# A change to a kernel

A Trainium2 kernel in raw Bass. Each change is traced through the code before it is run; then its result is given, and at the end why.

## The inputs

From the reference program:

~~~python
kernel_name = 'mk_adaln_ffn_d2_seqx_r8_ae1ce8'
~~~

The reference program's inputs, by name, type and shape:

~~~text
x: float32 [64, 32, 512]
cond_128: float32 [64, 128]
fside_S_0: float32 [32]
L0_cond_W0: float32 [128, 128]
L0_cond_b0: float32 [128]
L0_cond_W1: float32 [128, 128]
L0_cond_b1: float32 [128]
L0_cond_W2: float32 [128, 8]
L0_cond_b2: float32 [8]
L0_cond_weight: float32 [8, 32, 32, 1]
L0_cond_bias_k: float32 [8, 32]
L0_ffn_gate_q: int32 [1376, 512]
L0_ffn_gate_scale: float32 [1376]
L0_ffn_gate_A: float32 [512, 32]
L0_ffn_gate_B: float32 [32, 1376]
L0_ffn_up_q: int32 [1376, 512]
L0_ffn_up_scale: float32 [1376]
L0_ffn_up_A: float32 [512, 32]
L0_ffn_up_B: float32 [32, 1376]
L0_ffn_down_q: int32 [512, 1376]
L0_ffn_down_scale: float32 [512]
L0_ffn_down_A: float32 [1376, 32]
L0_ffn_down_B: float32 [32, 512]
L1_cond_weight: float32 [32, 8, 9]
L1_cond_c_weight: float32 [32, 128]
L1_ffn_weight: float32 [512, 512]
~~~

## The kernel

This version passes the check below. Parts that the changes do not touch are left out, as marked.

~~~python
from contextlib import ExitStack
from concourse import mybir
F32 = mybir.dt.float32
F32R = mybir.dt.float32r
BF16 = mybir.dt.bfloat16
I32 = mybir.dt.int32
ACT = mybir.ActivationFunctionType
ALU = mybir.AluOpType
AX_X = mybir.AxisListType.X
P = 128
B, S, H = 64, 32, 512
TOKENS = B * S
I = 1376
R = 32
EXPERTS = 8
TAPS, PAD = 9, 4
CONV_GROUPS = 4
Q_ZERO, Q_STEP, LR_SCALE = 7.5, 0.005, 0.02
FP8_MAX, AMAX_MIN = 448.0, 1e-12
HC = H // P
IC = -(-I // P)
GROUPS = TOKENS // P
GB = P // S
TILE = 512
TILES = TOKENS // TILE
TG = TILE // P
PHASES = H // P
SHIFTS = 3
Q = 2 * GB
# ... lines 30 to 37 stand in the diff
XMAX, WMAX = PHASES * GROUPS, PHASES * GROUPS + 2
W_SPREAD = 5
W_EACH = 3
W_STEPS = 4
ROUND_SCALE, ROUND_MIN = 2.0 ** 20, 1.5 * 2.0 ** 14
COND_WIDTHS = (B, P, P, EXPERTS, 1, 1, EXPERTS)
COND_AT = tuple(sum(COND_WIDTHS[:n]) for n in range(len(COND_WIDTHS)))
COND_COLS = sum(COND_WIDTHS)
OB = P // S
def width(ic):
# ... lines 48 to 54 stand in the diff
        def sem(name):
            return ctx.enter_context(nc.semaphore(name))
        ps = ctx.enter_context(nc.psum_tensor("ps", [P, 8, 512], F32))
        x_nat = sb("x_nat", [P, GROUPS, H], F32)
        conv_wt = sb("conv_wt", [P, SHIFTS, 2, P], F32R)
        ctx_rhs = sb("ctx_rhs", [P, GB, S], F32R)
        ctx_pick = sb("ctx_pick", [P, GROUPS], F32R)
        stage = sb("stage", [P, 2, H], F32R)
        diag = sb("diag", [P, P], F32)
        ident = sb("ident", [P, P], F32)
        ones = sb("ones", [P, P], F32)
        y_buf = sb("y_buf", [P, 2, H], F32)
        small = sb("small", [P, 9], F32)
        amax = sb("amax", [P, WMAX + HC], F32)
        x1_hi = sb("x1_hi", [P, HC, TILE], F32R)
        x1_lo = sb("x1_lo", [P, HC, TILE], F32R)
        down_w = sb("down_w", [P, IC, H], F32R)
        gate_b4 = sb("gate_b4", [P, I], F32R)
        up_b4 = sb("up_b4", [P, I], F32R)
        down_b4 = sb("down_b4", [P, H], F32R)
        lr_a_w = sb("lr_a_w", [P, HC, 2, 2, R], F32R)
        down_a_w = sb("down_a_w", [P, IC, 2, R], F32R)
        down_sb = sb("down_sb", [P, H], F32)
        agg_b = sb("agg_b", [P, TOKENS], F32)
        mix = sb("mix", [P, GROUPS, P], F32)
        a_buf = sb("a_buf", [P, 2, TILE], F32)
        b_buf = sb("b_buf", [P, 2, TILE], F32)
        sel = sb("sel", [P, P], F32R)
# ... lines 83 to 88 left out
        up_w = sb("up_w", [P, HC * I], F32R, phase1)
        h_hi = sb("h_hi", [P, IC, TILE], F32R, phase1)
        h_lo = sb("h_lo", [P, IC, TILE], F32R, phase1)
        phase1.close()
        early = ExitStack()
        pad_gate = sb("pad_gate", [P, 2 * HC * I], F32, early)
        cond_in_sb = sb("cond_in_sb", [P, COND_COLS], F32, early)
        h0 = sb("h0", [P, B], F32, early)
        h1 = sb("h1", [P, B], F32, early)
        logits = sb("logits", [B, EXPERTS], F32, early)
# ... lines 99 to 114 stand in the diff
        stage_up_b = sb("stage_up_b", [P, I], F32, early)
        stage_down_b = sb("stage_down_b", [P, H], F32, early)
        stage_down_a = sb("stage_down_a", [P, IC, R], F32, early)
        stage_conv = sb("stage_conv", [P, SHIFTS, P], F32, early)
        early.close()
        cond_sb, w0_sb, w1_sb, w2_sb, b0_sb, b1_sb, b2_sb = (
            cond_in_sb[0:rows, COND_AT[n]:COND_AT[n] + COND_WIDTHS[n]]
            for n, rows in enumerate((P, P, P, P, P, P, B)))
# ... lines 123 to 133 left out
        xt = [t[:] for t in xt_own] + [
            t[:].rearrange("p c t -> p (c t)")[:, 0:Q * (P + 2)].rearrange("p (q n) -> p q n", q=Q)
            for t in (x1_hi, x1_lo)]
# ... lines 137 to 139 left out
        ffn_f = mix[:].rearrange("p g q -> p (g q)")
        ffn_q = agg_b[:, 0:TOKENS // 2].bitcast(BF16)
        w_abs16 = agg_b[:, TOKENS // 2:TOKENS // 2 + H // 2].bitcast(BF16)
        w_m16 = agg_b[:, TOKENS // 2 + H // 2:TOKENS // 2 + H].bitcast(BF16)
# ... lines 144 to 149 stand in the diff
        scale_in = sem("scale_in")
        down_in = sem("down_in")
        conv_in = sem("conv_in")
        q_in = [sem(f"q_in{n}") for n in range(RING)]
        ffn_in = sem("ffn_in")
        out_done = [sem(f"out_done{n}") for n in range(2)]
        const_set = sem("const_set")
        mix_zero = sem("mix_zero")
        h0_mm, h0_act = sem("h0_mm"), sem("h0_act")
        h1_mm, h1_act = sem("h1_mm"), sem("h1_act")
        logit_mm = sem("logit_mm")
        soft = sem("soft")
# ... lines 162 to 171 stand in the diff
        scale_ready = sem("scale_ready")
        lra_hi, lra_ready = sem("lra_hi"), sem("lra_ready")
        lrb_hi, lrb_ready = sem("lrb_hi"), sem("lrb_ready")
        down_hi, down_ready = sem("down_hi"), sem("down_ready")
        conv_hi, conv_ready = sem("conv_hi"), sem("conv_ready")
        cond_mm = sem("cond_mm")
        xs_ready = sem("xs_ready")
        x1_hi_ready, x1_lo_ready = sem("x1_hi_ready"), sem("x1_lo_ready")
        p_mm, p_hi_ready, p_lo_ready = sem("p_mm"), sem("p_hi_ready"), sem("p_lo_ready")
        sel_mm, t4_hi_ready, t4_lo_ready = sem("sel_mm"), sem("t4_hi_ready"), sem("t4_lo_ready")
        q_mm, l_mm = sem("q_mm"), sem("l_mm")
        ag_ready, au_ready = sem("ag_ready"), sem("au_ready")
# ... lines 184 to 211 left out
        def slot_width(n):
            kind, ic = slots[n]
# ... lines 214 to 216 left out
        def slot_dram(n):
            kind, ic = slots[n]
            a = {"gate": gate_q, "up": up_q, "down": down_q}[kind]
            return a[:, H * ic:H * ic + slot_width(n)]
        def slot_weights(n):
            kind, ic = slots[n]
            w = {"gate": gate_w[:], "up": up_w[:], "down": down_w[:].rearrange("p c n -> p (c n)")}[kind]
            return w[:, H * ic:H * ic + slot_width(n)]
        def bank(ic, n):
            return 4 * (ic % 2) + n
        split_buf = [a_buf[:, 1, :], b_buf[:, 1, :], a_buf[:, 0, :], b_buf[:, 0, :]]
        pa = [h_hi[:, IC - 2, :], h_lo[:, IC - 2, :]]
        high_rows, low_rows = (slice(0, 64), slice(64, P)), (slice(64, P), slice(0, 64))
        t4 = [h_hi[:, IC - 1, :], h_lo[:, IC - 1, :]]
        steps = [(sum(STEPS[:n]), k) for n, k in enumerate(STEPS)]
        def by_chunk(ap, k):
            return ap[:, 0:k * H].rearrange("p (c q) -> p c q", c=HC)
        def conv_out(g, part):
            banks = ps[:, 2 * (g % 2):2 * (g % 2) + 2, :].rearrange("p k (b m n) -> p (k b) m n", b=2, m=2)
            return banks[:, :, part, :]
        def plain(ap):
# ... lines 238 to 253 stand in the diff
            sp.dma_start(cond_in_sb[:], cond_pack).then_inc(cond_in, 16)
# ... lines 255 to 273 stand in the diff
                load_slot(n)
            sp.dma_start(down_sb[:], down_s).then_inc(down_in, 16)
            sp.dma_start(stage_down_a[:].rearrange("p c r -> p (c r)"), down_a).then_inc(down_in, 16)
            sp.dma_start(stage_down_b[:], down_b).then_inc(down_in, 16)
            sp.dma_start(stage_conv[:].rearrange("p s n -> p (s n)"), conv_w).then_inc(conv_in, 16)
# ... lines 279 to 285 stand in the diff
                load_slot(n)
            sp.wait_ge(q_ready, 3 * IC)
            for t in range(2, TILES):
                sp.dma_start(x_nat[:, t * TG:(t + 1) * TG, :], x_tile(x, t)).then_inc(x_in[t], 16)
            def store(g):
                sp.wait_ge(stage_hi_ready, g + 1)
                sp.wait_ge(stage_lo_ready, g + 1)
                sp.dma_start(turned[g].rearrange("m p h -> p m h"), plain(stage[:])).then_inc(stored, 16)
            def load(g):
                sp.wait_ge(stored, 16 * (g + 1))
                if g < XT:
                    sp.wait_ge(q_mm, 2 * TILES * IC)
                    sp.wait_ge(xt_zero, XT)
                else:
                    sp.wait_ge(conv_mm, g - XT + 1)
# ... lines 301 to 303 left out
            for g in range((TILES - 1) * TG):
                if g == (TILES - 1) * TG - 1:
                    sp.wait_ge(cond_mm, TILES * HC)
                    sp.dma_start(ffn_f, ffn_w).then_inc(ffn_in, 16)
# ... lines 308 to 317 left out
            for n, (g, k) in enumerate(steps):
                sp.wait_ge(o_ready, n + 1)
                sp.dma_start(out[g * P:(g + k) * P, :].rearrange("(k p) h -> p k h", p=P),
                             o_buf[:, n % 2, 0:k * H].rearrange("p (k h) -> p k h", k=k)).then_inc(out_done[n % 2], 16)
            for n in range(2):
                sp.wait_ge(out_done[n], 16 * len(range(n, len(steps), 2)))
        @block.tensor
        def _(pe):
            mm = nc.tensor.matmul
# ... lines 327 to 329 left out
            pe.wait_ge(const_set, 1)
            keep_clock(WARM[0])
            pe.wait_ge(cond_in, 16)
            mm(ps[:, 0, 0:B], w0_sb, cond_sb, start=True, stop=True).then_inc(h0_mm, 1)
            keep_clock(WARM[1])
            pe.wait_ge(h0_act, 1)
            mm(ps[:, 1, 0:B], w1_sb, h0[:], start=True, stop=True).then_inc(h1_mm, 1)
            keep_clock(WARM[2])
            pe.wait_ge(h1_act, 1)
# ... lines 339 to 362 stand in the diff
                pe.wait_ge(pd_hi_ready, t + 1)
                pe.wait_ge(pd_lo_ready, t + 1)
                mm(ps[:, 7, :], sel[:], pd[:], start=True, stop=True).then_inc(seld_mm, 1)
            def down_low_rank(t, j):
# ... lines 367 to 369 left out
                mm(ps[:, 6 + j % 2, :], t4d[:, j * P:(j + 1) * P], down_b4[:],
                   start=True, stop=True).then_inc(down_l_mm, 1)
            def down(t, j):
                if j == 0:
                    pe.wait_ge(u_ready, t * IC + IC - 1)
                    if t == 0:
                        pe.wait_ge(down_ready, 1)
                if j >= 2:
                    pe.wait_ge(y_ready, t * TG + j - 1)
                for ic in range(IC):
# ... lines 380 to 388 left out
                    for part in (h_hi, h_lo):
                        first, end = ic == 0 and part is h_hi, ic == IC - 1 and part is h_lo
                        if j == 0:
                            low = mm(ps[0:2 * R, 6, :], down_a_w[0:k, ic].rearrange("p m r -> p (m r)"),
                                     part[0:k, ic, :], start=first, stop=end)
                        last = mm(ps[:, 4 + j % 2, :], part[0:k, ic, j * P:(j + 1) * P], down_w[0:k, ic, :],
                                  start=first, stop=end)
                if j == 0:
                    low.then_inc(pd_mm, 1)
# ... lines 398 to 413 stand in the diff
                   start=True, stop=True).then_inc(l_mm, 1)
            def spread(diagonal, to, mm_sem):
                pe.wait_ge(diagonal, 1)
                mm(ps[:, to, 0:P], ones[:], diag[:], start=True, stop=True).then_inc(mm_sem, 1)
            def convolve(g):
                pe.wait_ge(xt_in[g % XT], 16 * (g // XT + 1))
                if g == 0:
                    pe.wait_ge(conv_ready, 1)
                    pe.wait_ge(ctx_ready, 2)
                    pe.wait_ge(u_ready, TILES * IC)
                if g >= 2:
                    pe.wait_ge(z_ready, g - 1)
                for b in range(GB):
# ... lines 427 to 432 left out
                    if b % 2 == 1:
                        last = mm(bank_out[:, :, 0:P].rearrange("p b (f o) -> p b f o", f=PHASES),
                                  ctx_pick[:, g:g + 1].to_broadcast([P, P]),
                                  ctx_rhs[:, b - 1:b + 1].unsqueeze(2).to_broadcast([P, 2, PHASES, S]),
                                  start=False, stop=True)
                last.then_inc(conv_mm, 1)
            keep_clock(WARM[4])
            pe.wait_ge(mix_ready, 2)
# ... lines 441 to 470 stand in the diff
                    pe.wait_ge(y_ready, t * TG)
# ... lines 472 to 486 stand in the diff
                for ic in range(2, IC):
                    for m in range(2):
# ... lines 489 to 501 stand in the diff
                            convolve(CONV_FROM[j] + n)
            spread(x_diag, 6, x_row_mm)
            pe.wait_ge(wq_step, W_STEPS * HC)
            for n, (g, k) in enumerate(steps):
# ... lines 506 to 508 left out
                for j in range(k):
                    for c in range(HC):
                        last = mm(ps[:, 2 * (n % 2) + j, :], by_chunk(q_fp8[:, n % 2], k)[:, c, j * P:(j + 1) * P],
                                  ffn_q[:, c * H:(c + 1) * H], start=c == 0, stop=c == HC - 1)
                last.then_inc(ffn_mm, 1)
# ... lines 514 to 557 stand in the diff
                    activation(t4[m], ps[:, bank(1, 2 * m + 1), :], copy).then_inc(t4_hi_ready, 1)
            def convolution_high():
                act.wait_ge(conv_in, 4 * 16)
                activation(conv_wt[:, :, 0, :], stage_conv[:], copy).then_inc(conv_hi, 1)
                activation(ctx_pick[:], stage_mask[:, GB:], copy).then_inc(ctx_ready, 1)
                act.wait_ge(ctx_full, 1)
                activation(ctx_rhs[:].rearrange("p b o -> p (b o)"), y_buf[:, 1, 0:P], copy).then_inc(ctx_hi, 1)
            def down_parts_high(t):
                act.wait_ge(pd_mm, t + 1)
                activation(pd[0:2 * R, :], ps[0:2 * R, 6, :], copy, scale=LR_SCALE).then_inc(pd_hi_ready, 1)
            def down_high(t):
                act.wait_ge(seld_mm, t + 1)
                activation(t4d[:], ps[:, 7, :], copy).then_inc(t4d_hi_ready, 1)
            def h_high(t, ic):
# ... lines 572 to 574 left out
                activation(h_hi[0:k, ic, :], a_buf[0:k, ic % 2, :], copy).then_inc(h_hi_ready, 1)
            def stage_high(g):
# ... lines 577 to 579 left out
                activation(stage[:, 0, :], x_nat[:, g, :], copy).then_inc(stage_hi_ready, 1)
            def conv_low(g):
                act.wait_ge(conv_mm, g + 1)
                if g == 0:
                    act.wait_ge(h_ready, TILES * IC)
                if g >= 2:
                    act.wait_ge(z_ready, g - 1)
                activation(conv_part[:, g % 2, :].rearrange("p (b n) -> p b n", b=GB), conv_out(g, 1),
                           copy).then_inc(part_out, 1)
            for t in range(TILES):
                if t > 0:
                    x_a_high(t)
                else:
                    act.wait_ge(scale_ready, 2)
# ... lines 594 to 601 stand in the diff
                    activation(a_buf[0:k, ic % 2, :], ps[0:k, bank(ic, 0), :], copy,
                               scale=gate_sc[0:k, ic:ic + 1]).then_inc(ag_ready, 1)
# ... lines 604 to 611 stand in the diff
                        stage_high(t * TG - 1)
                    if ic == 1 and t == 0:
# ... lines 614 to 619 stand in the diff
                            act.wait_ge(w_steps, 5)
                        else:
                            act.wait_ge(wq_step, (c - 1) * W_STEPS + 1)
# ... lines 623 to 626 left out
                for j in range(TG):
                    if j == 0 and t < TILES - 1:
# ... lines 629 to 633 left out
                    if t == TILES - 1:
                        first, end = CONV_FROM[j], CONV_FROM[j] + CONV_AFTER[j]
# ... lines 636 to 640 left out
                        stage_high(t * TG + j)
                        for g in range(first + before, end):
# ... lines 643 to 646 left out
                    act.wait_ge(m_ready, n - 1)
                activation(by_chunk(v16[:, n % 2], k), t_t[:, :, g * P:(g + k) * P], ACT.Abs,
                           scale=x_round).then_inc(v_ready, 1)
# ... lines 650 to 658 stand in the diff
                    rows = slice(q * S, (q + 1) * S)
                    last = nc.gpsimd.tensor_tensor(w[rows, :], st[rows, :], plain(w[rows, :]), ALU.subtract)
                last.then_inc(lrb_ready, 1)
            def stage_low(g):
                pool.wait_ge(stage_hi_ready, g + 1)
                nc.gpsimd.tensor_tensor(stage[:, 1, :], x_nat[:, g, :], plain(stage[:, 0, :]),
                                        ALU.subtract).then_inc(stage_lo_ready, 1)
            for t in range(TILES):
                for ic in range(IC):
                    n = t * IC + ic
                    k = width(ic)
                    pool.wait_ge(h_hi_ready, n + 1)
                    nc.gpsimd.tensor_tensor(h_lo[0:k, ic, :], a_buf[0:k, ic % 2, :], plain(h_hi[0:k, ic, :]),
                                            ALU.subtract).then_inc(h_lo_ready, 1)
                    if ic == 3 and t > 0:
                        stage_low(t * TG - 1)
                for j in range(TG if t + 1 < TILES else TG - 1):
                    n = t * TG + j
                    pool.wait_ge(y_ready, n + 1)
                    nc.gpsimd.tensor_tensor(x_nat[:, n, :], y_buf[:, j % 2, :], x_nat[:, n, :],
                                            ALU.add).then_inc(x2_ready, 1)
                    if j < TG - 1:
                        stage_low(n)
            for n, (g, k) in enumerate(steps):
# ... lines 683 to 687 left out
                nc.gpsimd.tensor_tensor(q_raw[:, n % 2, 0:k * H], v_plus[:, n % 2, 0:k * H], m16[:, n % 2, 0:k * H],
                                        ALU.subtract).then_inc(q_raw_ready, 1)
        @block.vector
        def _(dve):
            v = nc.vector
            v.memset(ones[:], 1.0).then_inc(const_set, 1)
            dve.wait_ge(cond_in, 16)
            dve.wait_ge(logit_mm, 1)
            v.tensor_tensor(logits[:], ps[0:B, 2, 0:EXPERTS], b2_sb, ALU.add).then_inc(soft, 1)
            dve.wait_ge(soft, 1)
            v.tensor_reduce(stat[:, 0:1], logits[:], AX_X, ALU.max, negate=True).then_inc(soft, 1)
            dve.wait_ge(exp_done, 1)
            v.reciprocal(stat[:, 2:3], stat[:, 1:2]).then_inc(soft, 1)
            dve.wait_ge(soft, 3)
            v.tensor_scalar(att[:], probs[:], stat[:, 2:3], None, ALU.mult).then_inc(soft, 1)
            dve.wait_ge(att_tr, 1)
# ... lines 704 to 714 stand in the diff
                v.tensor_scalar(slot_weights(n), slot(n), Q_ZERO, None, ALU.subtract).then_inc(q_ready, 1)
# ... lines 716 to 723 stand in the diff
            def split_low(t, c):
                dve.wait_ge(x1_hi_ready, t * HC + c + 1)
                v.tensor_tensor(x1_lo[:, c, :], split_buf[c], plain(x1_hi[:, c, :]),
                                ALU.subtract).then_inc(x1_lo_ready, 1)
            def x_a_low(t):
                for m in range(2):
# ... lines 730 to 762 stand in the diff
                                ALU.subtract).then_inc(conv_ready, 1)
                dve.wait_ge(ctx_hi, 1)
                low = ctx_rhs[B:P].rearrange("p b o -> p (b o)")
                v.tensor_tensor(low, y_buf[B:P, 1, 0:P], plain(low), ALU.subtract).then_inc(ctx_ready, 1)
            def down_scaled(t, j):
                n = t * TG + j
# ... lines 769 to 771 left out
                v.tensor_tensor(y_buf[:, j % 2, :], ps[:, 4 + j % 2, :], down_sb[:], ALU.mult).then_inc(yq_ready, 1)
            def down_parts_low(t):
                dve.wait_ge(pd_hi_ready, t + 1)
                v.scalar_tensor_tensor(pd[2 * R:P, :], ps[0:2 * R, 6, :], LR_SCALE, plain(pd[0:2 * R, :]), ALU.mult,
                                       ALU.subtract).then_inc(pd_lo_ready, 1)
            def down_low(t):
                dve.wait_ge(t4d_hi_ready, t + 1)
                v.tensor_tensor(t4d[64:P, :], ps[64:P, 7, :], plain(t4d[64:P, :]), ALU.subtract).then_inc(
                    t4d_lo_ready, 1)
            def down_sum(t, j):
# ... lines 782 to 784 left out
                v.tensor_tensor(y_buf[:, j % 2, :], ps[:, 6 + j % 2, :], y_buf[:, j % 2, :],
                                ALU.add).then_inc(y_ready, 1)
# ... lines 787 to 811 left out
            def round_weight(n):
# ... lines 813 to 821 left out
                elif n % W_STEPS == 2:
                    v.tensor_tensor(w_m16, w_plus, w_m16, ALU.subtract).then_inc(wq_step, 1)
# ... lines 824 to 826 left out
            def conv_sum(g):
                dve.wait_ge(part_out, g + 1)
                if g == 0:
                    dve.wait_ge(q_mm, 2 * TILES * IC)
                v.tensor_tensor(t_t[:, :, g * P:(g + 1) * P].rearrange("p f (b o) -> p b f o", b=GB),
                                conv_out(g, 0).rearrange("p b (f o) -> p b f o", f=PHASES),
                                conv_part[:, g % 2, :].rearrange("p (b f o) -> p b f o", b=GB, f=PHASES),
                                ALU.add).then_inc(z_ready, 1)
# ... lines 835 to 837 left out
            for t in range(TILES):
                if t > 0:
                    x_a_low(t)
                for m in range(2):
                    dve.wait_ge(t4_hi_ready, 2 * t + m + 1)
                    v.tensor_tensor(t4[m][64:P], ps[64:P, bank(1, 2 * m + 1), :], plain(t4[m][64:P]),
                                    ALU.subtract).then_inc(t4_lo_ready, 1)
                for ic in range(IC):
                    n = t * IC + ic
                    k = width(ic)
# ... lines 848 to 859 stand in the diff
                    dve.wait_ge(au_ready, n + 1)
                    dve.wait_ge(l_mm, 2 * n + 2)
                    v.tensor_tensor(b, ps[0:k, bank(ic, 3), :], b, ALU.add).then_inc(u_ready, 1)
                    dve.wait_ge(silu_ready, n + 1)
                    dve.wait_ge(u_ready, n + 1)
                    v.tensor_tensor(a, a, b, ALU.mult).then_inc(h_ready, 1)
                    if t == TILES - 1:
# ... lines 867 to 872 left out
                            weight_scale()
                        if ic >= W_SPREAD:
                            first = W_EACH * (ic - W_SPREAD)
# ... lines 876 to 882 stand in the diff
                    for n in range(XT):
                        for at in (0, P + 1):
                            last = v.memset(plain(xt[n][:, :, at:at + 1]), 0.0)
                        last.then_inc(xt_zero, 1)
                down_parts_low(t)
# ... lines 888 to 893 stand in the diff
                        down_low(t)
                    down_sum(t, j)
                    if j == 2 and t + 1 < TILES:
                        split_mixed(t + 1)
                    if t == TILES - 1 and 0 < j < TG - 1:
                        for n in range(CONV_AFTER[j]):
                            conv_sum(CONV_FROM[j] + n)
            n = GROUPS - 1
            dve.wait_ge(y_ready, n + 1)
            v.tensor_tensor(x_nat[:, n, :], y_buf[:, n % 2, :], x_nat[:, n, :], ALU.add).then_inc(x2_ready, 1)
            dve.wait_ge(stage_hi_ready, n + 1)
            v.tensor_tensor(stage[:, 1, :], x_nat[:, n, :], plain(stage[:, 0, :]),
                            ALU.subtract).then_inc(stage_lo_ready, 1)
            for g in range(CONV_FROM[-1], GROUPS):
                conv_sum(g)
            dve.wait_ge(amax_ready, GROUPS)
# ... lines 910 to 912 left out
            v.tensor_scalar(x_round, x_inv, FP8_MAX, ROUND_SCALE, ALU.mult,
                            ALU.mult).then_inc(x_scale_ready, 1)
            v.tensor_scalar(x_scale, x_inv, FP8_MAX, None, ALU.mult).then_inc(x_scale_ready, 1)
            v.tensor_scalar(out_scale, x_max, 1.0 / FP8_MAX, None, ALU.mult).then_inc(x_scale_ready, 1)
# ... lines 917 to 919 left out
            def subtract(n, k):
# ... lines 921 to 964 left out
def kernel(x, cond_128, fside_S_0, L0_cond_W0, L0_cond_b0, L0_cond_W1, L0_cond_b1, L0_cond_W2, L0_cond_b2,
# ... lines 966 to 999 left out
    batch_mask = np.concatenate([row % GB == np.arange(GB), row // GB == np.arange(GROUPS)],
                                axis=1).astype(np.float32)
    sel = (np.arange(P)[:, None] % R == np.arange(P)[None, :] % R).astype(np.float32)
    arrays = {
# ... lines 1004 to 1013 left out
        "ffn_w": a(L1_ffn_weight)[order][:, order].reshape(HC, P, H).transpose(1, 0, 2).reshape(P, -1),
        "batch_mask": batch_mask, "ident": np.eye(P, dtype=np.float32), "sel": sel,
    }
    arrays = {f"in_{k}": np.ascontiguousarray(v) for k, v in arrays.items()}
    nc = bacc.Bacc("TRN2", target_bir_lowering=False, num_devices=1, dynamic_dma_scratch_size=1024)
    aps = [nc.dram_tensor(k, v.shape, mybir.dt.from_np(v.dtype), kind="ExternalInput").ap()
# ... lines 1020 to 1026 stand in the diff
    return result.reshape(B, S, H)
~~~

## The check

Each version is built for the chip and then run in the instruction-level simulator with its race detector on. The run must end, and the outputs must be finite and agree with the reference within bounds. A version can fail by a data race, a semaphore race, a deadlock, NaN or inf, wrong values, a read of memory that it has not written, or a refusal by the build. The simulator fills memory that was never written with NaN and refuses most reads of bytes that still belong to an earlier tile.

## Change 1, to the kernel above

~~~diff
--- before.py
+++ after.py
@@ -30,8 +30,10 @@
 CG = S // CONV_GROUPS
 STEPS = (1,) + (2,) * (GROUPS // 2 - 1) + (1,)
 RING = 8
-WARM = (5, 4, 1, 7, 4)
-BIAS_BANK = (4, 5, 7, 6)
+WARM = (5, 2, 1, 6, 2)
+MIX_BANK, BIAS_BANK = 5, 4
+FIRST_BANK = (6, 3, 7, MIX_BANK)
+EARLY = 6
 XT = 4
 CONV_AFTER = (3, 3, 2, 8)
 CONV_FROM = tuple(sum(CONV_AFTER[:j]) for j in range(TG))
@@ -48,7 +50,7 @@
     return min(P, I - ic * P)
 def build(nc, x, cond_pack, cond_w, bias_k, gate_q, up_q, gate_s, up_s,
           lr_a, gate_b, up_b, down_q, down_s, down_a, down_b, conv_w, ctx_w, fside, ffn_w,
-          batch_mask, ident_in, sel_in, turned, out):
+          batch_mask, ident_in, sel_in, turned, bias_row, out):
     with ExitStack() as ctx:
         def sb(name, shape, dt, stack=ctx):
             return stack.enter_context(nc.sbuf_tensor(name, shape, dt))
@@ -99,16 +101,16 @@
         probs = sb("probs", [B, EXPERTS], F32, early)
         att = sb("att", [B, EXPERTS], F32, early)
         att_t = sb("att_t", [EXPERTS, B], F32, early)
-        stat = sb("stat", [B, 4], F32, early)
+        stat = sb("stat", [B, 6], F32, early)
         bias_k_sb = sb("bias_k_sb", [EXPERTS, S], F32, early)
         cond_w_sb = sb("cond_w_sb", [EXPERTS, S // OB, P], F32, early)
-        att_bias = sb("att_bias", [EXPERTS, B, S], F32, early)
+        att_bias = sb("att_bias", [EXPERTS, TILE // S, S], F32, early)
         stage_lr_a = sb("stage_lr_a", [P, HC, 2, R], F32, early)
         stage_sel = sb("stage_sel", [P, P], F32, early)
         stage_mask = sb("stage_mask", [P, GB + GROUPS], F32, early)
         stage_side = sb("stage_side", [P, S], F32, early)
         stage_ctx_w = sb("stage_ctx_w", [P, S], F32, early)
-        used = 4 * (COND_COLS + 2 * B + 3 * EXPERTS + B + 4 + S + S // OB * P + B * S + HC * 2 * R + P
+        used = 4 * (COND_COLS + 2 * B + 3 * EXPERTS + B + 6 + S + S // OB * P + TILE + HC * 2 * R + P
                     + GB + GROUPS + S + S)
         pad_h = sb("pad_h", [P, (4 * IC * TILE - used) // 4 + 32], F32, early)
         stage_gate_b = sb("stage_gate_b", [P, I], F32, early)
@@ -144,6 +146,7 @@
         w_plus = agg_b[:, TOKENS // 2 + H:TOKENS // 2 + 2 * H]
         cond_in = sem("cond_in")
         mixw_in = sem("mixw_in")
+        sel_w_in = sem("sel_w_in")
         x_in = [sem(f"x_in{t}") for t in range(TILES)]
         lr_in = sem("lr_in")
         lrb_in = [sem(f"lrb_in{m}") for m in range(2)]
@@ -162,10 +165,10 @@
         exp_done = sem("exp_done")
         att_tr = sem("att_tr")
         att_ready = sem("att_ready")
-        att_rest = sem("att_rest")
         mix_mm = sem("mix_mm")
-        mix_ready = sem("mix_ready")
+        mix_ready, mix_saved, mix_rest = sem("mix_ready"), sem("mix_saved"), sem("mix_rest")
         aggb_mm, aggb_ready = sem("aggb_mm"), sem("aggb_ready")
+        row_mm, row_ready, row_stored, row_in = sem("row_mm"), sem("row_ready"), sem("row_stored"), sem("row_in")
         ctx_mm, ctx_sum, ctx_full = sem("ctx_mm"), sem("ctx_sum"), sem("ctx_full")
         ctx_hi, ctx_ready = sem("ctx_hi"), sem("ctx_ready")
         q_ready = sem("q_ready")
@@ -238,16 +241,12 @@
             return ap.bitcast(F32)
         def x_tile(dram, t):
             return dram[t * TILE:(t + 1) * TILE, :].rearrange("(g p) h -> p g h", p=P)
-        def expert_bias(engine, b0, b1):
-            return engine.tensor_tensor(
-                att_bias[:, b0:b1], att_t[:, b0:b1].unsqueeze(2).to_broadcast([EXPERTS, b1 - b0, S]),
-                bias_k_sb[:].unsqueeze(1).to_broadcast([EXPERTS, b1 - b0, S]), ALU.mult)
-        def spread_mix(copy, q, args):
-            for b in range(GB):
-                src = ps[q * S:(q + 1) * S, 5, :].rearrange("p (o g b) -> p b g o", g=GROUPS, b=GB)[:, b]
-                dst = mix[b * S:(b + 1) * S, :, b * S:(b + 1) * S].rearrange("p g (o q) -> p q g o", q=OB)[:, q]
-                last = copy(dst, src, *args)
-            return last
+        def mix_cells(src, q, b, g0, g1):
+            cells = src[q * S:(q + 1) * S, :].rearrange("p (o g b) -> p b g o", g=GROUPS, b=GB)[:, b, g0:g1]
+            blocks = mix[b * S:(b + 1) * S, g0:g1, b * S:(b + 1) * S].rearrange("p g (o q) -> p q g o", q=OB)[:, q]
+            return blocks, cells
+        mix_kept = plain(stage[:, 0, :])
+        row_sb = y_buf[0:B, 1, P:P + S]
         block = ctx.enter_context(nc.Block())
         @block.sync
         def _(sp):
@@ -255,19 +254,18 @@
             sp.dma_start(cond_w_sb[:].rearrange("k o p -> k (o p)"), cond_w).then_inc(mixw_in, 16)
             sp.dma_start(bias_k_sb[:], bias_k).then_inc(mixw_in, 16)
             sp.dma_start(ident[:], ident_in).then_inc(lr_in, 16)
-            sp.dma_start(stage_sel[:], sel_in).then_inc(lr_in, 16)
             sp.dma_start(stage_lr_a[:].rearrange("p c m r -> p (c m r)"), lr_a).then_inc(lr_in, 16)
-            sp.dma_start(x_nat[:, 0:TG, :], x_tile(x, 0)).then_inc(x_in[0], 16)
             def load_slot(n):
                 if n >= RING:
                     sp.wait_ge(q_ready, n - RING + 1)
                 sp.dma_start(slot(n), slot_dram(n)).then_inc(q_in[n % RING], 16)
+            load_slot(0)
+            sp.dma_start(x_nat[:, 0:TG, :], x_tile(x, 0)).then_inc(x_in[0], 16)
+            for n in range(1, 4):
+                load_slot(n)
             sp.dma_start(stage_gate_b[:], gate_b).then_inc(lrb_in[0], 16)
-            for n in range(2):
-                load_slot(n)
             sp.dma_start(stage_up_b[:], up_b).then_inc(lrb_in[1], 16)
-            for n in range(2, 4):
-                load_slot(n)
+            sp.dma_start(stage_sel[:], sel_in).then_inc(sel_w_in, 16)
             sp.dma_start(gate_sc[:], gate_s).then_inc(scale_in, 16)
             sp.dma_start(up_sc[:], up_s).then_inc(scale_in, 16)
             for n in range(4, RING):
@@ -279,7 +277,14 @@
             sp.dma_start(stage_mask[:], batch_mask).then_inc(conv_in, 16)
             sp.dma_start(stage_side[:], fside).then_inc(conv_in, 16)
             sp.dma_start(stage_ctx_w[:], ctx_w).then_inc(conv_in, 16)
-            for n in range(RING, 2 * IC):
+            sp.wait_ge(row_ready, 1)
+            sp.dma_start(bias_row, row_sb).then_inc(row_stored, 16)
+            for n in range(RING, RING + 3):
+                load_slot(n)
+            sp.wait_ge(row_stored, 16)
+            sp.dma_start(agg_b[:, TILE:], bias_row.rearrange("b o -> (b o)")[TILE:].partition_broadcast(P)
+                         ).then_inc(row_in, 16)
+            for n in range(RING + 3, 2 * IC):
                 load_slot(n)
             sp.dma_start(x_nat[:, TG:2 * TG, :], x_tile(x, 1)).then_inc(x_in[1], 16)
             for n in range(2 * IC, 3 * IC):
@@ -339,24 +344,25 @@
             mm(ps[0:B, 2, 0:EXPERTS], h1[:], w2_sb, start=True, stop=True).then_inc(logit_mm, 1)
             keep_clock(WARM[3])
             pe.wait_ge(soft, 4)
-            pe.wait_ge(lr_in, 3 * 16)
+            pe.wait_ge(lr_in, 2 * 16)
             nc.tensor.transpose(ps[0:EXPERTS, 3, 0:B], att[:], ident[0:B, 0:B]).then_inc(att_tr, 1)
             pe.wait_ge(att_ready, 1)
             pe.wait_ge(mixw_in, 2 * 16)
             for o in range(S // OB):
-                last = mm(ps[:, 5, o * B:(o + 1) * B], cond_w_sb[:, o, :], att_t[:], start=True, stop=True)
+                last = mm(ps[:, MIX_BANK, o * B:(o + 1) * B], cond_w_sb[:, o, :], att_t[:], start=True, stop=True)
             last.then_inc(mix_mm, 1)
-            def mixed_bias(t):
-                mm(ps[:, BIAS_BANK[t], :], ones[0:EXPERTS, :],
-                   att_bias[:].rearrange("k b s -> k (b s)")[:, t * TILE:(t + 1) * TILE],
-                   start=True, stop=True).then_inc(aggb_mm, 1)
             pe.wait_ge(att_ready, 2)
-            mixed_bias(0)
+            mm(ps[:, BIAS_BANK, :], ones[0:EXPERTS, :], att_bias[:].rearrange("k b s -> k (b s)"),
+               start=True, stop=True).then_inc(aggb_mm, 1)
+            mm(ps[0:B, 2, 0:S], att_t[:], bias_k_sb[:], start=True, stop=True).then_inc(row_mm, 1)
             def condition(t):
                 pe.wait_ge(x_in[t], 16)
                 for c in range(HC):
+                    to = FIRST_BANK[c] if t == 0 else c
+                    if to == MIX_BANK:
+                        pe.wait_ge(mix_saved, 1)
                     for g in range(t * TG, (t + 1) * TG):
-                        last = mm(ps[:, c, (g % TG) * P:(g % TG + 1) * P], x_nat[:, g, c * P:(c + 1) * P],
+                        last = mm(ps[:, to, (g % TG) * P:(g % TG + 1) * P], x_nat[:, g, c * P:(c + 1) * P],
                                   mix[:, g, :], start=True, stop=True)
                     last.then_inc(cond_mm, 1)
             def down_repeat(t):
@@ -398,16 +404,19 @@
                 last.then_inc(down_mm, 1)
                 if j > 0:
                     down_low_rank(t, j)
-            def quantised(t, ic, m):
-                if t == 0:
+            def quantised_chunk(t, ic, m, c):
+                if t == 0 and c == 0:
                     pe.wait_ge(q_ready, 2 * ic + m + 1)
                 w = (gate_w, up_w)[m]
                 k = width(ic)
+                for part in (x1_hi, x1_lo):
+                    last = mm(ps[0:k, bank(ic, 2 * m), :], w[:, H * ic + c * k:H * ic + (c + 1) * k],
+                              part[:, c, :], start=c == 0 and part is x1_hi, stop=c == HC - 1 and part is x1_lo)
+                if c == HC - 1:
+                    last.then_inc(q_mm, 1)
+            def quantised(t, ic, m):
                 for c in range(HC):
-                    for part in (x1_hi, x1_lo):
-                        last = mm(ps[0:k, bank(ic, 2 * m), :], w[:, H * ic + c * k:H * ic + (c + 1) * k],
-                                  part[:, c, :], start=c == 0 and part is x1_hi, stop=c == HC - 1 and part is x1_lo)
-                last.then_inc(q_mm, 1)
+                    quantised_chunk(t, ic, m, c)
             def low_rank(t, ic, m):
                 w = (gate_b4, up_b4)[m]
                 mm(ps[0:width(ic), bank(ic, 2 * m + 1), :], w[:, ic * P:ic * P + width(ic)], t4[m],
@@ -441,30 +450,33 @@
             condition(0)
             def context():
                 pe.wait_ge(conv_in, 4 * 16)
-                pe.wait_ge(aggb_ready, 1)
                 for m in range(2):
-                    last = mm(ps[m * B:(m + 1) * B, 4, 0:S], cond_sb, stage_ctx_w[:], start=True, stop=True)
+                    last = mm(ps[m * B:(m + 1) * B, 3, 0:S], cond_sb, stage_ctx_w[:], start=True, stop=True)
                 last.then_inc(ctx_mm, 1)
-                pe.wait_ge(aggb_ready, 3)
             for t in range(TILES):
                 if t == 0:
                     pe.wait_ge(lra_ready, 1)
+                    pe.wait_ge(aggb_ready, 1)
+                    pe.wait_ge(row_ready, 1)
                 for c in range(HC):
-                    if t == 0 and c > 0:
-                        if c == 1:
-                            pe.wait_ge(att_rest, 1)
-                        mixed_bias(c)
                     pe.wait_ge(x1_hi_ready, t * HC + c + 1)
                     pe.wait_ge(x1_lo_ready, t * HC + c + 1)
                     for part in (x1_hi, x1_lo):
                         last = mm(ps[:, bank(0, 1), :], lr_a_w[:, c].rearrange("p m v r -> p (m v r)"),
                                   part[:, c, :], start=c == 0 and part is x1_hi,
                                   stop=c == HC - 1 and part is x1_lo)
-                last.then_inc(p_mm, 1)
-                quantised(t, 0, 0)
-                quantised(t, 0, 1)
+                    if c == HC - 1:
+                        last.then_inc(p_mm, 1)
+                    if t == 0:
+                        quantised_chunk(0, 0, 0, c)
+                        quantised_chunk(0, 0, 1, c)
+                        quantised_chunk(0, 1, 0, c)
                 if t == 0:
+                    quantised(0, 1, 1)
                     context()
+                else:
+                    quantised(t, 0, 0)
+                    quantised(t, 0, 1)
                 pe.wait_ge(p_hi_ready, 2 * (t + 1))
                 pe.wait_ge(p_lo_ready, 2 * (t + 1))
                 if t > 0:
@@ -472,15 +484,16 @@
                 for m in range(2):
                     mm(ps[:, bank(1, 2 * m + 1), :], sel[:], pa[m], start=True, stop=True).then_inc(sel_mm, 1)
                 if t == 0:
+                    pe.wait_ge(ag_ready, 1)
+                    quantised(0, 2, 0)
                     pe.wait_ge(lrb_ready, 2)
                 for m in range(2):
-                    if t == 0 and m == 0:
-                        pe.wait_ge(ctx_sum, 1)
-                    if t == 0 and m == 1:
-                        pe.wait_ge(aggb_ready, TILES)
-                    quantised(t, 1, m)
+                    if t > 0:
+                        quantised(t, 1, m)
                     pe.wait_ge(t4_hi_ready, 2 * t + m + 1)
                     pe.wait_ge(t4_lo_ready, 2 * t + m + 1)
+                    if t == 0 and m == 1:
+                        pe.wait_ge(ctx_sum, 1)
                     low_rank(t, 0, m)
                 low_rank(t, 1, 0)
                 low_rank(t, 1, 1)
@@ -489,13 +502,16 @@
                         pe.wait_ge((g_ready, u_ready)[m], t * IC + ic - 1)
                         if t == TILES - 1 and ic == W_SPREAD and m == 0:
                             spread(w_diag, bank(ic, 1), w_row_mm)
-                        quantised(t, ic, m)
+                        if t > 0 or ic > 2 or m > 0:
+                            quantised(t, ic, m)
                         if t == TILES - 1 and ic == W_SPREAD and m == 0:
                             pe.wait_ge(w_steps, 1)
                         low_rank(t, ic, m)
                 for j in range(TG):
                     down(t, j)
                     if t + 1 < TILES and j == TG - 2:
+                        if t == 0:
+                            pe.wait_ge(mix_rest, OB * GB)
                         condition(t + 1)
                     if t == TILES - 1:
                         for n in range(CONV_AFTER[j]):
@@ -514,44 +530,61 @@
         @block.scalar
         def _(act):
             copy, activation = ACT.Copy, nc.scalar.activation
+            def load_table(n, func):
+                activation(stat[:, 3 + n:4 + n], ones[0:B, 0:1], func)
+            act.wait_ge(const_set, 1)
+            load_table(0, ACT.Gelu)
             act.wait_ge(cond_in, 16)
             act.wait_ge(h0_mm, 1)
             activation(h0[:], ps[:, 0, 0:B], ACT.Gelu, bias=b0_sb).then_inc(h0_act, 1)
             act.wait_ge(h1_mm, 1)
             activation(h1[:], ps[:, 1, 0:B], ACT.Gelu, bias=b1_sb).then_inc(h1_act, 1)
+            load_table(1, ACT.Exp)
             act.wait_ge(soft, 2)
             activation(probs[:], logits[:], ACT.Exp, bias=stat[:, 0:1], accum_out=stat[:, 1:2]).then_inc(exp_done, 1)
-            act.wait_ge(lr_in, 3 * 16)
-            activation(sel[:], stage_sel[:], copy)
+            load_table(2, ACT.Silu)
+            act.wait_ge(lr_in, 2 * 16)
             activation(lr_a_w[:, :, :, 0, :], stage_lr_a[:], copy).then_inc(lra_hi, 1)
             act.wait_ge(mix_mm, 1)
             act.wait_ge(mix_zero, 1)
             for q in range(2, OB):
-                last = spread_mix(activation, q, (copy,))
+                for b in range(GB):
+                    last = activation(*mix_cells(ps[:, MIX_BANK, :], q, b, 0, TG), copy)
             last.then_inc(mix_ready, 1)
+            def split_high(t, c):
+                act.wait_ge(xs_ready, t * HC + c + 1)
+                activation(x1_hi[:, c, :], split_buf[c], copy).then_inc(x1_hi_ready, 1)
             def split_mixed(t):
                 for c in range(HC):
-                    act.wait_ge(xs_ready, t * HC + c + 1)
-                    activation(x1_hi[:, c, :], split_buf[c], copy).then_inc(x1_hi_ready, 1)
-            def keep_bias(t):
-                act.wait_ge(aggb_mm, t + 1)
-                activation(agg_b[:, t * TILE:(t + 1) * TILE], ps[:, BIAS_BANK[t], :], copy).then_inc(aggb_ready, 1)
+                    split_high(t, c)
+            def low_rank_high(m):
+                act.wait_ge(lrb_in[m], 16)
+                activation((gate_b4, up_b4)[m][:], (stage_gate_b, stage_up_b)[m][:], copy).then_inc(lrb_hi, 1)
             def x_a_high(t):
                 act.wait_ge(p_mm, t + 1)
                 for m, rows in enumerate(high_rows):
                     activation(pa[m][rows], ps[rows, bank(0, 1), :], copy, scale=LR_SCALE).then_inc(p_hi_ready, 1)
-            keep_bias(0)
-            act.wait_ge(lrb_in[0], 16)
-            activation(gate_b4[:], stage_gate_b[:], copy).then_inc(lrb_hi, 1)
-            split_mixed(0)
-            act.wait_ge(lrb_in[1], 16)
-            activation(up_b4[:], stage_up_b[:], copy).then_inc(lrb_hi, 1)
+            act.wait_ge(aggb_mm, 1)
+            activation(agg_b[:, 0:TILE], ps[:, BIAS_BANK, :], copy).then_inc(aggb_ready, 1)
+            act.wait_ge(mix_ready, 2)
+            activation(mix_kept, ps[:, MIX_BANK, :], copy).then_inc(mix_saved, 1)
+            split_high(0, 0)
+            split_high(0, 1)
+            low_rank_high(0)
+            split_high(0, 2)
+            split_high(0, 3)
+            low_rank_high(1)
+            act.wait_ge(sel_w_in, 16)
+            activation(sel[:], stage_sel[:], copy)
             x_a_high(0)
-            act.wait_ge(down_in, 3 * 16)
-            activation(down_a_w[:, :, 0, :], stage_down_a[:], copy).then_inc(down_hi, 1)
-            activation(down_b4[:], stage_down_b[:], copy).then_inc(down_hi, 1)
-            for t in range(1, TILES):
-                keep_bias(t)
+            def spread_rest(q):
+                act.wait_ge(mix_saved, 1)
+                for b in range(GB):
+                    activation(*mix_cells(mix_kept, q, b, TG, GROUPS), copy).then_inc(mix_rest, 1)
+            def down_weights_high():
+                act.wait_ge(down_in, 3 * 16)
+                activation(down_a_w[:, :, 0, :], stage_down_a[:], copy).then_inc(down_hi, 1)
+                activation(down_b4[:], stage_down_b[:], copy).then_inc(down_hi, 1)
             def repeated_high(t):
                 for m in range(2):
                     act.wait_ge(sel_mm, 2 * t + m + 1)
@@ -594,8 +627,6 @@
                 for ic in range(IC):
                     n = t * IC + ic
                     k = width(ic)
-                    if n == 0:
-                        repeated_high(t)
                     act.wait_ge(q_mm, 2 * n + 1)
                     if ic >= 2:
                         act.wait_ge(h_lo_ready, n - 1)
@@ -604,8 +635,10 @@
                     act.wait_ge(q_mm, 2 * n + 2)
                     activation(b_buf[0:k, ic % 2, :], ps[0:k, bank(ic, 2), :], copy,
                                scale=up_sc[0:k, ic:ic + 1]).then_inc(au_ready, 1)
-                    if ic == 0 and t > 0:
+                    if ic == 0:
                         repeated_high(t)
+                    if n == 0:
+                        down_weights_high()
                     if ic >= 1:
                         h_high(t, ic - 1)
                     if ic == 3 and t > 0:
@@ -614,6 +647,8 @@
                         convolution_high()
                     act.wait_ge(g_ready, n + 1)
                     activation(a_buf[0:k, ic % 2, :], a_buf[0:k, ic % 2, :], ACT.Silu).then_inc(silu_ready, 1)
+                    if t == 0 and 4 <= ic < 4 + OB:
+                        spread_rest(ic - 4)
                     if t == TILES - 1 and W_SPREAD <= ic < W_SPREAD + HC:
                         c = ic - W_SPREAD
                         if c == 0:
@@ -650,9 +685,7 @@
         @block.gpsimd
         def _(pool):
             nc.gpsimd.memset(mix[:], 0.0).then_inc(mix_zero, 1)
-            pool.wait_ge(att_ready, 1)
-            pool.wait_ge(mixw_in, 2 * 16)
-            expert_bias(nc.gpsimd, TILE // S, B).then_inc(att_rest, 1)
+            pool.wait_ge(x1_lo_ready, HC)
             for m, (w, st) in enumerate(((gate_b4, stage_gate_b), (up_b4, stage_up_b))):
                 pool.wait_ge(lrb_hi, m + 1)
                 for q in (1, 3):
@@ -704,11 +737,18 @@
             v.tensor_copy(att_t[:], ps[0:EXPERTS, 3, 0:B]).then_inc(att_ready, 1)
             dve.wait_ge(att_ready, 1)
             dve.wait_ge(mixw_in, 2 * 16)
-            expert_bias(v, 0, TILE // S).then_inc(att_ready, 1)
+            first = TILE // S
+            v.tensor_tensor(att_bias[:], att_t[:, 0:first].unsqueeze(2).to_broadcast([EXPERTS, first, S]),
+                            bias_k_sb[:].unsqueeze(1).to_broadcast([EXPERTS, first, S]),
+                            ALU.mult).then_inc(att_ready, 1)
+            dve.wait_ge(lra_hi, 1)
+            v.tensor_tensor(lr_a_w[:, :, :, 1, :], stage_lr_a[:], plain(lr_a_w[:, :, :, 0, :]),
+                            ALU.subtract).then_inc(lra_ready, 1)
             dve.wait_ge(mix_mm, 1)
             dve.wait_ge(mix_zero, 1)
             for q in range(2):
-                last = spread_mix(v.tensor_copy, q, ())
+                for b in range(GB):
+                    last = v.tensor_copy(*mix_cells(ps[:, MIX_BANK, :], q, b, 0, TG))
             last.then_inc(mix_ready, 1)
             def convert(n):
                 dve.wait_ge(q_in[n % RING], 16 * (n // RING + 1))
@@ -716,8 +756,10 @@
             def split_mixed(t):
                 for c in range(HC):
                     dve.wait_ge(cond_mm, t * HC + c + 1)
-                    v.tensor_tensor(split_buf[c], ps[:, c, :], agg_b[:, t * TILE:(t + 1) * TILE],
+                    v.tensor_tensor(split_buf[c], ps[:, FIRST_BANK[c] if t == 0 else c, :], agg_b[:, t * TILE:(t + 1) * TILE],
                                     ALU.add).then_inc(xs_ready, 1)
+                    if c == 0 and t == 0:
+                        convert(2)
                     if c > 0:
                         split_low(t, c - 1)
                 split_low(t, HC - 1)
@@ -730,33 +772,33 @@
                     dve.wait_ge(p_hi_ready, 2 * t + m + 1)
                     v.scalar_tensor_tensor(pa[m][low_rows[m]], ps[high_rows[m], bank(0, 1), :], LR_SCALE,
                                            plain(pa[m][high_rows[m]]), ALU.mult, ALU.subtract).then_inc(p_lo_ready, 1)
-            dve.wait_ge(lra_hi, 1)
-            v.tensor_tensor(lr_a_w[:, :, :, 1, :], stage_lr_a[:], plain(lr_a_w[:, :, :, 0, :]),
-                            ALU.subtract).then_inc(lra_ready, 1)
+            dve.wait_ge(row_mm, 1)
+            v.tensor_copy(row_sb, ps[0:B, 2, 0:S]).then_inc(row_ready, 1)
             convert(0)
             convert(1)
             dve.wait_ge(aggb_ready, 1)
             split_mixed(0)
+            for n in range(3, EARLY):
+                convert(n)
             dve.wait_ge(scale_in, 2 * 16)
             v.tensor_scalar(gate_sc[:], gate_sc[:], Q_STEP, None, ALU.mult).then_inc(scale_ready, 1)
             v.tensor_scalar(up_sc[:], up_sc[:], Q_STEP, None, ALU.mult).then_inc(scale_ready, 1)
             x_a_low(0)
-            convert(2)
-            convert(3)
-            dve.wait_ge(down_hi, 2)
-            v.tensor_tensor(down_a_w[:, :, 1, :], stage_down_a[:], plain(down_a_w[:, :, 0, :]), ALU.subtract)
-            for q in (1, 3):
-                rows = slice(q * S, (q + 1) * S)
-                v.tensor_tensor(down_b4[rows, :], stage_down_b[rows, :], plain(down_b4[rows, :]), ALU.subtract)
-            dve.wait_ge(down_in, 3 * 16)
-            v.tensor_scalar(down_sb[:], down_sb[:], Q_STEP, None, ALU.mult).then_inc(down_ready, 1)
             dve.wait_ge(conv_in, 4 * 16)
             dve.wait_ge(ctx_mm, 1)
-            v.tensor_tensor(y_buf[:, 0, 0:S], ps[:, 4, 0:S], stage_side[:], ALU.add).then_inc(ctx_sum, 1)
+            v.tensor_tensor(y_buf[:, 0, 0:S], ps[:, 3, 0:S], stage_side[:], ALU.add).then_inc(ctx_sum, 1)
             dve.wait_ge(ctx_sum, 1)
             v.tensor_tensor(y_buf[:, 1, 0:P].rearrange("p (b o) -> p b o", b=GB),
                             y_buf[:, 0, 0:S].unsqueeze(1).to_broadcast([P, GB, S]),
                             stage_mask[:, 0:GB].unsqueeze(2).to_broadcast([P, GB, S]), ALU.mult).then_inc(ctx_full, 1)
+            def down_weights_low():
+                dve.wait_ge(down_hi, 2)
+                v.tensor_tensor(down_a_w[:, :, 1, :], stage_down_a[:], plain(down_a_w[:, :, 0, :]), ALU.subtract)
+                for q in (1, 3):
+                    rows = slice(q * S, (q + 1) * S)
+                    v.tensor_tensor(down_b4[rows, :], stage_down_b[rows, :], plain(down_b4[rows, :]), ALU.subtract)
+                dve.wait_ge(down_in, 3 * 16)
+                v.tensor_scalar(down_sb[:], down_sb[:], Q_STEP, None, ALU.mult).then_inc(down_ready, 1)
             def convolution_low():
                 dve.wait_ge(conv_hi, 1)
                 v.tensor_tensor(conv_wt[:, :, 1, :], stage_conv[:], plain(conv_wt[:, :, 0, :]),
@@ -848,12 +890,11 @@
                     a, b = a_buf[0:k, ic % 2, :], b_buf[0:k, ic % 2, :]
                     if t == 0 and ic == 2:
                         convolution_low()
+                    if t == 0 and ic == 1:
+                        down_weights_low()
                     if t == 0:
-                        for later in range(2 * ic + 4, min(2 * ic + 6, 2 * IC)):
+                        for later in range(EARLY + 2 * ic, EARLY + 2 * ic + 2):
                             convert(later)
-                        if 2 * ic + 4 >= 2 * IC:
-                            for later in range(2 * IC + 2 * (ic - IC + 2), 2 * IC + 2 * (ic - IC + 3)):
-                                convert(later)
                     dve.wait_ge(ag_ready, n + 1)
                     dve.wait_ge(l_mm, 2 * n + 1)
                     v.tensor_tensor(a, ps[0:k, bank(ic, 1), :], a, ALU.add).then_inc(g_ready, 1)
@@ -876,7 +917,7 @@
                             for n in range(first, min(first + W_EACH, W_STEPS * HC)):
                                 round_weight(n)
                 if t == 0:
-                    for later in range(2 * IC + 4, 3 * IC):
+                    for later in range(EARLY + 2 * IC, 3 * IC):
                         convert(later)
                 if t == TILES - 1:
                     dve.wait_ge(q_mm, 2 * TILES * IC)
@@ -888,6 +929,8 @@
                 for j in range(TG):
                     down_scaled(t, j)
                     if j == 0:
+                        if t == 0:
+                            dve.wait_ge(row_in, 16)
                         if t == TILES - 1:
                             for n in range(CONV_AFTER[0]):
                                 conv_sum(n)
@@ -1020,7 +1063,8 @@
            for k, v in arrays.items()]
     out = nc.dram_tensor("out", (TOKENS, H), F32, kind="ExternalOutput").ap()
     turned = nc.dram_tensor("turned", (GROUPS, 2, P, H), F32, kind="Internal").ap()
-    build(nc, *aps, turned, out)
+    bias_row = nc.dram_tensor("bias_row", (B, S), F32, kind="Internal").ap()
+    build(nc, *aps, turned, bias_row, out)
     r = run_bass_kernel_spmd(nc, [arrays], core_ids=[0])
     result = np.empty((TOKENS, H), np.float32)
     result[:, order] = r.results[0]["out"]
~~~

### Trace

1. Hunks in order.
   - Constants: WARM counts; MIX_BANK 5, BIAS_BANK 4, FIRST_BANK (6,3,7,5), EARLY 6.
   - `build` gains `bias_row`.
   - `stat` grows to 6 columns, `att_bias` shrinks to 16x32, and `used` follows.
   - Semaphores: `sel_w_in`, `mix_saved`, `mix_rest` and four `row_*` arrive; `att_rest` goes.
   - Helpers: `mix_cells`, `mix_kept` (in `stage`), `row_sb` (in `y_buf`).
   - SP: loads reordered; bias row stored to DRAM and broadcast into `agg_b[:, TILE:]`.
   - PE: row matmul in bank 2, first conditioning in FIRST_BANK, chunked `quantised`, context in bank 3, `mix_rest` wait.
   - ACT: table preloads, `mix_saved`, `spread_rest`, moved weight splits.
   - Pool: bias work dropped, `x1_lo_ready` wait.
   - DVE: `att_bias`, `lr_a_w` low part, row copy, conversion schedule, `down_weights_low`.
   - Host: `bias_row` DRAM tensor.

2. Does the early overlay still fit? In words: 338+128+24+64+6+32+1024+512+256+128+20+32+32 = 2596, or 10384 bytes. `pad_h` brings the total to 22656, 128 past the 22528 bytes of `h_hi`, so the bias stages still begin in `h_lo`. `pa` and `t4` are chunks 9 and 10, from byte 18432. The five stages sum to 16000 bytes, so they end near 16128 of `h_lo`, below its chunk 9.

3. The staging tensors after `att_bias` now sit lower. `stage_lr_a`, `stage_sel` and `stage_mask` fall in `h_hi` chunk 4, and the side and context weights around chunk 5. Is a chunk overwritten while still needed? `h_high(0,4)` runs at ic=5. The mask is last read by `convolution_high()` at ic=1; DVE awaits its later `ctx_hi` in `convolution_low()` at ic=2, ahead of a `g_ready` that ACT awaits before `h_high(0,4)`. DVE reads mask and side before its first `g_ready`. `cond_sb` in chunk 0 is read by PE in `context()`, ahead of `low_rank(0,0,0)`, on which `h_ready` depends. The lower addresses do no harm.

4. Table preloads write `stat[:, 3:6]`; columns 0 to 2 carry the softmax. The input `ones` is awaited through `const_set`. These columns are never read, and ACT rewrites the memory only after its wait for `mix_ready` 2, which DVE raises behind its `lra_hi` wait.

5. Bias row: `mm(ps[0:B, 2, 0:S], att_t[:], bias_k_sb[:], ...)` gives [64,32] = att · bias_k, the sum that the old route formed. Bank 2 last held the logits, which DVE read before `att_ready`. Can `keep_clock(WARM[4])` overwrite bank 2? Its lines are left out, but in the passing code WARM[3] ran right behind the logits matmul while DVE could be reading bank 2, and WARM[4] ran behind banks 4 and 5 while both were being read. So the printed order leaves it other banks. DVE copies after `row_mm`, and PE passes `pe.wait_ge(row_ready, 1)` before `quantised_chunk(0,0,1,0)` starts bank 2.

6. SP waits `row_ready`, stores, then loads slots 8..10 (needing `q_ready` 1..3), waits `row_stored` 16, and broadcasts 2048-512 = 1536 columns into `agg_b[:, 512:]`, also 1536 wide. The Trainium skill's DMA page says ordering between DMAs comes from the completion semaphore at its full increment; that wait is there. Is `row_sb` overwritten during its store? The context writes columns 0:128 of `y_buf[:,1]`, while the row uses 128:160. `down_scaled(0,1)` overwrites all of it, but `dve.wait_ge(row_in, 16)` stands at j=0. That same wait precedes `split_mixed(1)` at j=2, the first reader of the broadcast columns.

7. First conditioning. Bank 6 is free; bank 3 held the transpose, read before `att_ready` 1; bank 7 is free; bank 5 waits `mix_saved`. ACT's whole-bank read of bank 5 follows `mix_ready` 2, so it meets no DVE read. Before that, ACT takes quadrants 2 and 3 and DVE 0 and 1; the skill's PSUM page allows different quadrants together.
   `split_mixed(0)` reads FIRST_BANK[c], matching `condition(0)`. For t>0 both use bank c.

8. The chunk loop interleaves banks 1, 0, 2 and 4, one accumulation group per bank, so no `first_mm` clears another's bits. Bank 4 held the bias: `aggb_ready` 1 is awaited. Every group starts at c=0 with `x1_hi` and stops at c=3 with `x1_lo`.
   `q_mm` counts (0,0)=1, (0,1)=2, (1,0)=3, (1,1)=4, then (2,0)=5, the order ACT's 2n+1 and 2n+2 expect. The ic=2, m=0 product is skipped in the later loop, so it is issued once.

9. Bank reuse after that. `quantised(0,1,1)` writes bank 6 after `x1_lo_ready` 4, so DVE has read it. `context()` writes bank 3, also past that wait. `sel` writes 5 and 7, likewise. `quantised(0,2,0)` writes bank 0 after `ag_ready` 1, which is ACT's read of gate 0. `low_rank(0,0,1)` writes bank 3 after `ctx_sum` 1, DVE's read. `low_rank(0,0,0)` writes bank 1 after `p_hi_ready` and `p_lo_ready` 2.

10. Does that `ag_ready` wait close a cycle? ACT reaches ic=0 after `x_a_high(0)` and `scale_ready`; the old `repeated_high` before the `q_mm` wait is gone and now follows `au_ready`. It needs `sel_mm`, issued by PE before the `ag_ready` wait. PE then needs `lrb_ready` 2: Pool has `x1_lo_ready` 4 and ACT's two `lrb_hi`, both earlier. `t4_lo_ready` comes after DVE's context work, whose `ctx_mm` and `conv_in` precede. No cycle.

11. Does ACT overwrite `a_buf[:,0]`, split buffer 2, before DVE's `split_low` reads it? `q_mm` 1 requires PE past `x1_lo_ready` 4, so it is read.

12. Conversions: 0, 1, then 2 inside the split, 3..5, then 6+2ic and 7+2ic for ic=0..10 (6..27), then 28..32. All 33 in order, matching the ring wait `q_ready >= n-7`. `quantised(0,1,1)` needs 4 and `quantised(0,2,0)` needs 5, both met by the early batch. `quantised(0,3,0)` needs 7, from DVE's ic=0. Slots 4..7 are issued before SP's `row_ready` wait.

13. `mix_kept` lies in `stage[:,0]`. `spread_rest(0..3)` runs at ic 4..7 of t=0 on ACT; the printed `stage_high` calls come at t > 0, after ACT waits for `p_mm` 2, which PE raises behind its `mix_rest` wait. Copies cover groups 4..15, while the early ones cover 0..3. Increments are 4x4 = 16, and PE waits `OB * GB` = 16 before `condition(1)`. Source and destination both have shape [32, groups, 8], with the old index mapping.

14. Moved weights: `down_weights_high` is at ACT n=0, ahead of its `g_ready` wait, and `down_weights_low` at DVE ic=1 waits `down_hi` 2. `stage_down_b` begins in `h_lo` chunk 5, which Pool writes only after `h_hi_ready` 6. PE still waits `down_ready`. `sel` is copied before `x_a_high(0)`, whose `p_hi_ready` PE waits for. `lr_in` now carries two DMAs, and both waits ask for 32. No printed wait on `att_rest` or a higher `aggb_ready` remains.

15. Forecast: no fault was met. The riskiest new access is the `row_sb` store and broadcast, closed by `sp.wait_ge(row_stored, 16)` and `dve.wait_ge(row_in, 16)`. Next is bank 0 for `quantised(0,2,0)`, closed by `pe.wait_ge(ag_ready, 1)`. Residual doubt lies in lines left out, such as `keep_clock`. The version is expected to pass.

Verdict before the run: it passes the check (chance of passing: 86 in 100).

### Result

The version passed the check. It also gave the right result on a Trainium2 chip.

## Why change 1 passed

A near version failed with a data race:

~~~text
PsumBankConflict: PSUM bank conflict (core 0): Activation READ(ps) and the earlier DVE READ(ps) both use PSUM bank 5, partitions 0-31, and nothing orders them: the earlier instruction is DVE instruction #12 and engine Activation is only synchronized with DVE instructions through #7.
Prior Instruction I-3303 : DVE TensorCopy out=[dt.float32@mix_set+196704:[[2048, 32], [128, 4], [4, 8]]] in=[dt.float32@ps_set+2563:[[4096, 32], [4, 4], [64, 8]]] 
Current Instruction I-2470 : ACT Activation out=[dt.float32@stage_set:[[1024, 128], [1, 512]]] in=[dt.float32@ps_set+2560:[[4096, 128], [1, 512]], 0, 1, 0] func=ActivationFunctionType.Copy  update:S[mix_saved]++1
~~~

From that version to this one (the hunks that bear on the fault; 5 others are left out):

~~~diff
--- before.py
+++ after.py
@@ -567,4 +567,5 @@
             act.wait_ge(aggb_mm, 1)
             activation(agg_b[:, 0:TILE], ps[:, BIAS_BANK, :], copy).then_inc(aggb_ready, 1)
+            act.wait_ge(mix_ready, 2)
             activation(mix_kept, ps[:, MIX_BANK, :], copy).then_inc(mix_saved, 1)
             split_high(0, 0)
~~~

The easiest place to break was ACT's new whole-bank copy `activation(mix_kept, ps[:, MIX_BANK, :], copy)`. It reads bank 5 on all 128 partitions. Just before it, bank 5 is read in parts: DVE's `for q in range(2)` takes partitions 0-63, and ACT's `for q in range(2, OB)` takes 64-127. Those parts lie in different quadrants, but the whole-bank copy overlaps DVE's.

The line that keeps it right is `act.wait_ge(mix_ready, 2)`. ACT and DVE each raise `mix_ready` once, on their last copy, so the value 2 includes DVE's last read.

The near version lacks that line. Its message names the pair: DVE instruction #12 (I-3303), reading partitions 0-31 of bank 5, and ACT's I-2470, which updates `mix_saved`. ACT was synchronized with DVE only through #7; the link is likely `aggb_mm`, whose matmul follows DVE's `att_bias` product. The five other differing hunks are not printed; the heading above the diff counts them as not bearing on the fault.

The deciding rule comes from the Trainium skill's PSUM page and the message: two engines may not access one bank and quadrant at once, reads against reads included. The passing version also gave the right result on a chip; the near version on a chip is not run.

The trace in hindsight. The deciding step is 7: it sets "ACT's whole-bank read of bank 5 follows `mix_ready` 2" against DVE's reads in quadrants 0 and 1, the pair the near message names. Step 15 ranked the bias-row store and bank 0 as riskiest and did not name this line, though step 7 had already closed it.

The overlay total of 2596 words, the 16 increments of `mix_rest` and the conversions 0 to 32 recount correctly.

Step 5 inferred the banks of `keep_clock`, whose lines are left out; the pass shows no conflict from them in the runs made. The residual doubt in step 15 over unseen lines is settled for this version to the same extent.

To carry over. When a change adds a read of a whole PSUM bank that two engines were reading by separate quadrants, check that the new read waits for the other engine's last partial read, since reads against reads also collide.
